# A change to a kernel

A Trainium2 kernel in raw Bass. Each change is traced through the code before it is run; then its result is given, and at the end why.

## The inputs

From the reference program:

~~~python
kernel_name = 'mk_hybrid_d1_jaxref_r8_982b76'
~~~

The reference program's inputs, by name, type and shape:

~~~text
L0_attn_a_x: float32 [4, 512, 128]
L0_attn_a_Wq: float32 [128, 128]
L0_attn_a_bq: float32 [128]
L0_attn_a_Wk: float32 [128, 128]
L0_attn_a_bk: float32 [128]
L0_attn_a_Wv: float32 [128, 128]
L0_attn_a_bv: float32 [128]
L0_attn_a_Wo: float32 [128, 128]
L0_attn_a_bo: float32 [128]
L0_attn_b_norm_g: float32 [128]
L0_attn_b_norm_b: float32 [128]
L0_attn_b_Wconcept: float32 [128, 128]
L0_attn_b_bconcept: float32 [128]
L0_attn_b_Wcg: float32 [128, 128]
L0_attn_b_bcg: float32 [128]
L0_attn_b_Wfg: float32 [64, 128]
L0_attn_b_bfg: float32 [64]
L0_attn_b_Wtg: float32 [1, 128]
L0_attn_b_btg: float32 [1]
L0_attn_b_Wband: float32 [4, 128]
L0_attn_b_bband: float32 [4]
L0_attn_b_Wsp: float32 [128, 128]
L0_attn_b_freq_importance: float32 [64]
L0_attn_b_log_decay: float32 [64]
L0_attn_b_frequencies: float32 [64]
L0_attn_b_dt: float32 [64]
L0_attn_b_Wgate: float32 [128, 128]
L0_attn_b_bgate: float32 [128]
L0_attn_b_Wfs: float32 [128, 128]
L0_attn_b_output_scale: float32 [1]
L0_attn_b_norm2_g: float32 [128]
L0_attn_b_norm2_b: float32 [128]
L0_attn_b_W1: float32 [512, 128]
L0_attn_b_b1: float32 [512]
L0_attn_b_W2: float32 [128, 512]
L0_attn_b_b2: float32 [128]
L0_ffn_W1: float32 [8, 512, 128]
L0_ffn_W2: float32 [8, 128, 512]
L0_ffn_Wr: float32 [8, 128]
~~~

## The kernel

This version passes the check below. Parts that the changes do not touch are left out, as marked.

~~~python
import math
from contextlib import ExitStack
import concourse.bass as bass
import numpy as np
from concourse import mybir
ALU = mybir.AluOpType
ACT = mybir.ActivationFunctionType
AX = mybir.AxisListType
F32 = mybir.dt.float32
BF16 = mybir.dt.bfloat16
I32 = mybir.dt.int32
U32 = mybir.dt.uint32
P = 128
B, S, D = 4, 512, 128
NT = B * S // P
# ... lines 16 to 18 left out
NE, DFF = 8, 512
FT = DFF // P
NSLOT = (2 * NT * P + NE * (P - 1)) // P
GT = TPB
NG = NT // GT
def full_tiles(groups):
    return max(0, -(-(2 * groups * GT * P - NE * (P - 1)) // P))
STAGE_GROUPS = (NG - 2, NG - 1, NG)
FIRST = (0, full_tiles(NG - 2), full_tiles(NG - 1), NSLOT)
STAGES = len(STAGE_GROUPS)
REGION = B * S + P
MW_PIECES = 4
ROW = D + 1
# ... lines 32 to 45 left out
    def __init__(self, engine, semaphore, base=0):
        self.engine, self.semaphore, self.count, self.base = engine, semaphore, 0, base
# ... lines 48 to 61 left out
    def sem(name):
        made.append(nc.alloc_semaphore(f"{tag}_{name}"))
        return made[-1]
    ctx.callback(clear)
    return sem
def bc(ap, n, at):
    shape = list(ap.shape)
    return ap.unsqueeze(at).to_broadcast(shape[:at] + [n] + shape[at:])
# ... lines 70 to 74 left out
def over_slot_tiles(engine, step, steps=NSLOT + 3, begin=0):
    for i in range(begin, UNROLLED):
        step(i, i % 4)
    with engine.Fori(UNROLLED, LOOPED, 4) as i:
        for u in range(4):
            step(i + u, u)
    for i in range(LOOPED, steps):
        step(i, i % 4)
class Router:
    def __init__(self, nc, ctx, c, mw, pads, xs_dram, s_weights):
        def sb(name, shape, dt=F32):
            return ctx.enter_context(nc.sbuf_tensor(f"r_{name}", shape, dt))
# ... lines 87 to 91 left out
        self.rows = sb("rows", [P, 2, NT, ROW])
# ... lines 93 to 100 left out
        self.before = sb("before", [P, NT + 1, NE], BF16)
        self.pos = sb("pos", [P, NT, NE])
        self.mine = sb("mine", [P, NT, 2, NE])
        self.slot = sb("slot", [P, NT, 2])
# ... lines 105 to 121 left out
    def begin(self, sem, x, bank_t, bank_r, bank_n):
# ... lines 123 to 134 left out
        self.s_lg, self.s_lgc = sem("logits"), sem("logits_copied")
        self.s_ch = sem("chosen")
        self.s_rank = sem("ranks")
        self.s_total = sem("totals")
        self.s_gap = sem("gap")
        self.s_egap = sem("exp_gap")
        self.s_gate = sem("expert_gates")
        self.s_slot = sem("slots")
        self.s_off = sem("expert_offsets")
        self.s_pads = sem("pad_offsets")
        self.s_pad = sem("pad_rows_written")
        self.s_scat = sem("scattered")
        self.chain = None
    def start(self, dve):
        self.chain = Chain(dve, self.s_chain)
        self.chain.did(dve.memset(self.taken[:, :], 0.0))
        self.chain.did(dve.memset(self.reached[:, 0:1], 0.0))
        self.chain.link(dve.memset(self.before[:, 0, :], 0.0))
    def moments(self, dve, g, tiles=range(GT)):
# ... lines 154 to 161 left out
    def rescale(self, dve, g, tiles=range(GT)):
        dve.wait_ge(self.s_rstd, g + 1)
        for t in tiles:
            n = g * GT + t
            dve.tensor_scalar(self.rows[:, 0, n, 0:D], self.x[:, n, :], self.mv[:, n, 0:1], self.rstd[:, n:n + 1],
                              ALU.subtract, ALU.mult).then_inc(self.s_xn, 1)
    def normalize(self, dve, g):
        self.rescale(dve, g)
    def highest(self, dve, g, src, k):
        ch, ts = self.chain, slice(g * GT, (g + 1) * GT)
        work, top = self.work[:, ts, :], self.top[:, k, ts]
        ch.link(dve.tensor_reduce(top, src[:, ts, :], AX.X, ALU.max))
        ch.link(dve.tensor_tensor(work, src[:, ts, :], bc(top, NE, 2), ALU.is_equal))
        ch.link(dve.tensor_tensor(work, work, bc(self.c["falling"][:, :], GT, 1), ALU.mult))
    def first_of(self, dve, g, k):
        ch, ts = self.chain, slice(g * GT, (g + 1) * GT)
        work, first = self.work[:, ts, :], self.first[:, ts]
        ch.link(dve.tensor_reduce(first, work, AX.X, ALU.max))
        ch.link(dve.tensor_tensor(self.oh[:, k, ts, :], work, bc(first, NE, 2), ALU.is_equal))
    def choice(self, dve, g, part):
        ch, ts = self.chain, slice(g * GT, (g + 1) * GT)
        if part == 0:
# ... lines 184 to 187 left out
        elif part == 1:
# ... lines 189 to 191 left out
        elif part == 2:
# ... lines 193 to 205 left out
    def first_choice(self, dve, g):
        self.choice(dve, g, 0)
        self.choice(dve, g, 1)
    def second_choice(self, dve, g):
        self.choice(dve, g, 2)
        self.choice(dve, g, 3)
# ... lines 212 to 215 left out
    def slots(self, dve, g):
        ch, ts = self.chain, slice(g * GT, (g + 1) * GT)
        dve.wait_ge(self.s_rank, g + 1)
        ch.link(dve.tensor_tensor(self.pos[:, ts, :], self.rank_sums(g).rearrange("p (t e) -> p t e", e=NE),
                                  bc(self.c["region"][:, :], GT, 1), ALU.add))
        for k in range(2):
            ch.did(dve.tensor_tensor(self.mine[:, ts, k, :], self.oh[:, k, ts, :], self.pos[:, ts, :], ALU.mult))
        ch.settle()
        ch.link(dve.tensor_reduce(self.slot[:, ts, :], self.mine[:, ts, :, :], AX.X, ALU.add))
        dve.tensor_copy(self.sloti[:, ts, :], self.slot[:, ts, :]).then_inc(self.s_slot, 1)
    def plan(self, dve, s):
# ... lines 227 to 266 left out
    def inverse_root(self, pool, g):
        ts = slice(g * GT, (g + 1) * GT)
        pool.wait_ge(self.s_mv, (g + 1) * GT)
        pool.tensor_scalar(self.std[:, ts], self.mv[:, ts, 1], EPS, None, ALU.add).then_inc(self.s_var, 1)
        pool.wait_ge(self.s_var, g + 1)
        pool.tensor_tensor(self.rstd[:, ts], self.std[:, ts], self.c["minus_half"][:, 0, :], ALU.pow).then_inc(self.s_rstd, 1)
    def copies(self, act, g):
        self.copy_T(act, g)
        self.copy_rows(act, g)
    def copy_T(self, act, g):
        act.wait_ge(self.s_t, g + 1)
        if g:
            act.wait_ge(self.s_lg, g)
        act.activation(self.xnT[:, :], self.bank_t(g), ACT.Copy).then_inc(self.s_tc, 1)
    def copy_logits(self, act, g):
        act.wait_ge(self.s_lg, g + 1)
        act.activation(self.lg[:, g * GT:(g + 1) * GT, :].rearrange("p t e -> p (t e)"), self.logit_sums(g),
                       ACT.Copy).then_inc(self.s_lgc, 1)
    def copy_rows(self, act, g):
        act.wait_ge(self.s_xn, (g + 1) * GT)
        act.activation(self.rows[:, 1, g * GT:(g + 1) * GT, 0:D], self.rows[:, 0, g * GT:(g + 1) * GT, 0:D],
# ... lines 288 to 291 left out
    def transposes(self, pe, g):
        pe.wait_ge(self.s_xn, GT * g + GT)
        if g:
            pe.wait_ge(self.s_tc, g)
        for t in range(GT):
            mm = pe.transpose(self.bank_t(g)[:, t * P:(t + 1) * P], self.rows[:, 0, GT * g + t, 0:D],
                              self.c["ident"][:, :])
        mm.then_inc(self.s_t, 1)
    def logits(self, pe, g):
        pe.wait_ge(self.s_weights, 16)
        pe.wait_ge(self.s_tc, g + 1)
        if g:
            pe.wait_ge(self.s_slot, g)
        for t in range(GT):
            mm = pe.matmul(self.logit_sums(g)[:, t * NE:(t + 1) * NE], self.xnT[:, t * P:(t + 1) * P],
                           self.mw["wr"][:, :], start=True, stop=True)
        mm.then_inc(self.s_lg, 1)
    def ranks(self, pe, g):
        flat = lambda a: a.rearrange("p a b -> p (a b)")
        pe.wait_ge(self.s_ch, g + 1)
        pe.matmul(self.rank_sums(g), self.c["before_bf"][:, :], flat(self.chosen[:, g * GT:(g + 1) * GT, :]),
                  start=True, stop=False)
        pe.matmul(self.rank_sums(g), self.c["ones_bf"][:, :], flat(self.before[:, g * GT:(g + 1) * GT, :]),
                  start=False, stop=True).then_inc(self.s_rank, 1)
    def totals(self, pe, s):
        pe.wait_ge(self.s_slot, STAGE_GROUPS[s])
        if s:
            pe.wait_ge(self.s_off, 2 * s)
        pe.matmul(self.total_sums(s), self.c["ones_bf"][:, :], self.before[:, STAGE_GROUPS[s] * GT, :], start=True,
# ... lines 321 to 327 left out
        sp.dma_start(self.xs_dram[NE * REGION:NE * REGION + NE * P, :],
                     self.pad_rows[NE * P:2 * NE * P, :]).then_inc(self.s_pad, 16)
    def rows_written(self, sp, s, pads=NE):
        if s == STAGES - 1:
            sp.wait_ge(self.s_pad, 16 * pads)
        sp.wait_ge(self.s_scat, 16 * 2 * GT * STAGE_GROUPS[s])
        sp.wait_ge(self.s_off, 2 * (s + 1))
    def numbers(self, pool):
        pool.tensor_copy(self.rows[:, :, :, D:ROW].rearrange("p k t o -> p (k t o)"),
                         self.c["row_number"][:, :]).then_inc(self.s_number, 1)
        pool.wait_ge(self.s_number, 1)
    def scatter(self, pool, g, k, tiles=range(GT)):
        pool.wait_ge(self.s_slot, g + 1)
        if k:
            pool.wait_ge(self.s_copy, g + 1)
        else:
            pool.wait_ge(self.s_xn, (g + 1) * GT)
        for t in tiles:
            n = g * GT + t
            pool.indirect_dma_start(self.xs_dram[:, :], bass.IndirectOffsetOnAxis(self.sloti[:, n, k:k + 1], 0),
                                    self.rows[:, k, n, :], None).then_inc(self.s_scat, 16)
class Experts:
    SHAPES = {"xg": ([P, 4, ROW], F32), "xgT": ([P, 2, P], F32), "w1": ([P, 2, DFF], F32), "hT": ([P, 2, DFF], F32),
              "y": ([P, 4, D], F32), "target": ([P, 4], F32), "targeti": ([P, 4], U32), "ytok": ([P, 2, NT, D], F32)}
    def __init__(self, ps, x, c, mw, router, xs_dram, ys_dram, s_weights):
        self.ps, self.x, self.c, self.mw, self.router = ps, x, c, mw, router
        self.xs_dram, self.ys_dram, self.s_weights = xs_dram, ys_dram, s_weights
    def begin(self, sem, buffers, staged):
# ... lines 356 to 370 left out
        self.s_res = [[sem(f"results_loaded{k}_{g}") for g in range(NG)] for k in range(2)]
# ... lines 372 to 383 left out
    def vector(self, dve, i, u):
        j = i
        if active(j):
            if isinstance(j, int) and j == 0:
                dve.wait_ge(self.s_weights, 16 * 2 * MW_PIECES)
            self.planned(dve, j)
            w = dve.value_load(self.router.eoff[0:1, bass.ds(j, 1)], min_val=0, max_val=(NE - 1) * DFF)
            if later(j, 2):
                dve.wait_ge(self.s_m1, j - 1)
            dve.tensor_copy(self.w1[:, u % 2, :], self.mw["w1"][:, bass.ds(w, DFF)]).then_inc(self.s_w1, 1)
        j = i - 1
        if active(j):
            q = (u - 1) % 4
            if later(j, 4):
                dve.wait_ge(self.s_y, (j - 3) * 2)
            dve.wait_ge(self.s_x, j + 1)
            dve.tensor_copy(self.target[:, q:q + 1], self.xg[:, q, D:ROW]).then_inc(self.s_tgt, 1)
        j = i - 3
        if active(j):
            q = (u - 3) % 4
            if later(j, 4):
                dve.wait_ge(self.s_st[q], (j - q) * 4)
            dve.wait_ge(self.s_tgt, j + 1)
            dve.tensor_copy(self.targeti[:, q:q + 1], self.target[:, q:q + 1]).then_inc(self.s_y, 1)
            dve.wait_ge(self.s_m2, j + 1)
            dve.tensor_copy(self.y[:, q, :], self.psY(u + 1)).then_inc(self.s_y, 1)
# ... lines 410 to 422 left out
    def tensor(self, pe, i, u):
        j = i
        if active(j):
            if isinstance(j, int) and j == 0:
                pe.wait_ge(self.s_weights, 16 * 2 * MW_PIECES)
            pe.wait_ge(self.s_xg[u], (j - u) * 4 + 16)
            if later(j, 1):
                pe.wait_ge(self.s_xc, j)
            pe.transpose(self.psX(), self.xg[:, u, 0:D], self.c["ident"][:, :]).then_inc(self.s_x, 1)
        j = i - 1
        if active(j):
            pe.wait_ge(self.s_xc, j + 1)
            pe.wait_ge(self.s_w1, j + 1)
            if later(j, 2):
                pe.wait_ge(self.s_h, j - 1)
            for f in range(FT):
                mm = pe.matmul(self.psH(u + 1)[:, f * P:(f + 1) * P], self.w1[:, (u + 1) % 2, f * P:(f + 1) * P],
                               self.xgT[:, (u + 1) % 2, :], start=True, stop=True)
            mm.then_inc(self.s_m1, 1)
        j = i - 2
        if active(j):
            self.planned(pe, j)
            w = pe.value_load(self.router.eoff[0:1, bass.ds(j, 1)], min_val=0, max_val=(NE - 1) * DFF)
            pe.wait_ge(self.s_h, j + 1)
            if later(j, 2):
                pe.wait_ge(self.s_y, (j - 1) * 2)
            for f in range(FT):
                mm = pe.matmul(self.psY(u), self.hT[:, u % 2, f * P:(f + 1) * P],
                               self.mw["w2"][:, bass.ds(w + f * P, P)], start=(f == 0), stop=(f == FT - 1))
            mm.then_inc(self.s_m2, 1)
# ... lines 453 to 489 left out
    def store(self, sp, out):
# ... lines 491 to 493 left out
        sp.wait_ge(self.s_stored, 16 * NG)
def last_experts(nc, experts, out):
    with ExitStack() as ctx:
        sem = phase_semaphores(nc, ctx, "moe1")
        experts.begin(sem, {k: ctx.enter_context(nc.sbuf_tensor(f"moe1_{k}", shape, dt))
# ... lines 499 to 522 left out
NH, DH = 16, 8
HG = 4
UNITS = B * NH // HG
GROUPS = NH // HG
MROW = 9 * DH
KROWS = MROW + 2
SLOTS = 7
# ... lines 530 to 532 left out
def attention(nc, ps, x, x_rows, c, consts, att, parts_dram, router, turns, experts, store, load_moe_weights, load_ssm_weights):
    with ExitStack() as ctx:
        def sb(name, shape, dt=F32):
            return ctx.enter_context(nc.sbuf_tensor(f"at_{name}", shape, dt))
        sem = phase_semaphores(nc, ctx, "at")
        w = {k: sb(f"w_{k}", list(v.shape)) for k, v in att.items()}
        hats = sb("hats", [P, 2, SLOTS, HG, S], BF16)
        hatq, hatk = hats[:, 0, :, :, :], hats[:, 1, :, :, :]
# ... lines 541 to 545 left out
        mT = sb("mT", [2 * HG, S], BF16)
        oT_more = sb("oT_more", [P, S])
        oT = lambda u: oT_more if u % 5 == 4 else w["rotary"][:, u % 5, :]
        rden = sb("rden", [P, NH])
# ... lines 550 to 563 left out
        part = carve(6 * S).bitcast(BF16).rearrange("p (a k i t) -> p a k i t", a=2, k=2, i=3)
# ... lines 565 to 570 left out
        s_mv, s_std, s_xn, s_t, s_xc = sem("moments"), sem("std"), sem("xn"), sem("xnT_psum"), sem("xnT_copied")
        s_pr, s_rot, s_v = sem("projected"), sem("rotated"), sem("values")
        s_full, s_p0, s_r1, s_p1, s_p2 = (sem(f"split{k}") for k in range(5))
        s_store = [sem(f"parts_stored{b}") for b in range(B)]
        s_hat = [sem(f"hat{i}") for i in range(SLOTS)]
# ... lines 576 to 584 left out
        router_bank = lambda g: bankM if g < NG - 2 else ps[:, 1, :]
        router.begin(sem, x, router_bank, router_bank, lambda s: router_bank(STAGE_GROUPS[s] - 1))
        turns.begin(sem)
        turns.later(sem)
        idle = Carver(router.rows[:, :, :, :].rearrange("p k t o -> p (k t o)"))
        angle_temp = idle.take(4 * (TPB + 1) * NF)
        bias_temp = [idle.take(TOK)[0:3, :] for k in range(2)]
        early, late_q, late_k = Carver(vall[:, :, :].rearrange("p t d -> p (t d)")), \
            Carver(hatq[:, FREED, :, :].bitcast(F32).rearrange("p s h t -> p (s h t)")), \
            Carver(hatk[:, FREED, :, :].bitcast(F32).rearrange("p s h t -> p (s h t)"))
        home = {"w1": late_q, "hT": late_q, "ytok": late_k}
        experts.begin(sem, {k: home.get(k, early).make(shape, dt) for k, (shape, dt) in Experts.SHAPES.items()}, staged=True)
# ... lines 597 to 600 left out
        NA, NB_ = len(A_CHUNKS), 10
# ... lines 602 to 604 left out
        def tail_rounds_before(u):
            b, r = u // GROUPS, 0
            if b == 0:
                return 0
# ... lines 609 to 629 stand in the diff
                pe.wait_ge(s_xn, TPB * (b + 1))
                if b >= 2:
# ... lines 632 to 646 left out
                                   w["wv"][:, :], start=True, stop=True)
                mm.then_inc(s_pr, 1)
# ... lines 649 to 655 stand in the diff
                    pe.matmul(bankA(n)[:, col:col + (t + 1) * P], hatq[0:MROW, slot, h, t * P:(t + 1) * P],
                              hatk[0:MROW, slot, h, 0:(t + 1) * P], start=True, stop=True)
# ... lines 658 to 660 left out
            def b_chunk(u, k):
                n, slot = NB_ * u + k, u % SLOTS
# ... lines 663 to 666 left out
                for h, t, bank, col in B_CHUNKS[k // 2]:
                    if bank == k % 2:
                        mm = pe.matmul(bankB(n)[:, col:col + WIDTH[t]], hatk[0:KROWS, slot, h, t * P:(t + 1) * P],
                                       hatq[0:KROWS, slot, h, t * P:S], start=True, stop=True)
                mm.then_inc(s_b, 1)
            def pv(u, t):
                b, g = u // GROUPS, u % GROUPS
# ... lines 674 to 680 left out
                for h in range(HG):
                    chunk, col = PLACE[h, t]
                    mm = pe.matmul(bankO[32 * h:32 * h + 32, t * P:S], vext[:, t, HG * g + h, :],
# ... lines 684 to 687 left out
            def max_rows(u):
                pe.wait_ge(s_mh, 2 * (u + 1))
                if u:
                    bank_m_read(("rows", u - 1))
                out = bankM.bitcast(BF16)
                for t in range(TPB):
                    mm = pe.transpose(out[0:2 * HG, t * P:(t + 1) * P],
                                      mh[:, t, :, :].rearrange("p i h -> p (i h)"), c["ident_bf"][:, :])
                mm.then_inc(s_mt, 1)
            def bank_m_read(use):
                what, n = use
                pe.wait_ge(*{"rows": (s_mc, n + 1), "tail": (s_tc, n + 1), "transposes": (router.s_tc, n + 1),
                             "logits": (router.s_lgc, n + 1), "ranks": (router.s_slot, n + 1)}[what])
            def tail(b, r):
                last, dst = b == B - 1, tail_bank(b, r)
                if r == 0:
                    pe.wait_ge(s_oc, GROUPS * (b + 1))
# ... lines 705 to 710 left out
                for t in range(TPB):
                    to = dst[:, t * P:(t + 1) * P]
                    if r < 4:
                        mm = pe.transpose(to, oT(GROUPS * b + t)[:, r * P:(r + 1) * P], c["ident"][:, :])
# ... lines 715 to 719 left out
            def route(what, group):
                {"transposes": router.transposes, "logits": router.logits, "ranks": router.ranks,
                 "totals": router.totals}[what](pe, group)
            def unread(bank, n):
                for _ in range(n):
                    pe.matmul(ps[:, bank, :].rearrange("p (k n) -> p k n", n=P), c["ident"][:, :], bc(c["ident"][:, :], TPB, 1),
# ... lines 726 to 740 left out
            for u in range(2):
                for k in range(NA):
# ... lines 743 to 748 left out
                    elif (u, k) > (0, 2):
                        pe.matmul(ps[:, 5, :].rearrange("p (k n) -> p k n", n=P), c["ident_bf"][:, :],
                                  bc(c["ident_bf"][:, :], TPB, 1), start=True, stop=True)
# ... lines 752 to 756 left out
            used = ("rows", 0)
            for u in range(UNITS):
                for j in range(NA):
# ... lines 760 to 766 left out
                    if j == 4 and u + 1 < UNITS:
                        bank_m_read(used)
                        max_rows(u + 1)
                        used = ("rows", u + 1)
                    if j % 2 and (u, k) in TAIL:
                        bank_m_read(used)
                        b, r = TAIL[u, k]
# ... lines 774 to 813 stand in the diff
            def moments(b):
                dve.wait_ge(s_x[b], 16)
# ... lines 816 to 820 left out
            def normalize(b):
                ts = slice(b * TPB, (b + 1) * TPB)
                dve.wait_ge(s_std, b + 1)
                ch.link(dve.reciprocal(rstd[:, ts], std[:, ts]))
                if b >= 2:
                    dve.wait_ge(s_t, b - 1)
                for t in range(TPB):
                    n = b * TPB + t
                    dve.tensor_scalar(xn[:, b % 2, t, :], x[:, n, :], mv[:, n, 0:1], rstd[:, n:n + 1],
                                      ALU.subtract, ALU.mult).then_inc(s_xn, 1)
# ... lines 831 to 837 left out
            def values(b):
                dve.wait_ge(s_pr, 5 * b + 5)
                dve.tensor_tensor(vall[:, b * TPB:(b + 1) * TPB, :],
                                  ps[:, 6 + b % 2, :].rearrange("p (t d) -> p t d", d=D),
                                  bc(w["bv"][:, :], TPB, 1), ALU.add).then_inc(s_v, 1)
            def rests(b):
                for k in range(2):
                    dve.wait_ge(s_full, 2 * b + k + 1)
                    dve.wait_ge(s_p0, 2 * b + k + 1)
                    if b:
                        dve.wait_ge(s_p2, 2 * (b - 1) + k + 1)
                    dve.tensor_tensor(rest[:, k, :], full[:, b % 2, k, :], part[:, b % 2, k, 0, :],
# ... lines 850 to 878 left out
            def tail(b, r):
                bank = tail_bank(b, r)
                dve.wait_ge(s_tt, 6 * b + r + 1)
                if r < 4:
# ... lines 883 to 887 left out
                    dve.reciprocal(rden[:, :], o[:, :, DH]).then_inc(s_rd, 1)
                    dve.wait_ge(s_rd, 4 * b + r + 1)
                    dve.tensor_tensor(on[:, r, :].rearrange("p (h d) -> p h d", d=DH), o[:, :, 0:DH],
                                      bc(rden[:, :], DH, 2), ALU.mult).then_inc(s_tc, 1)
# ... lines 892 to 895 left out
                    xb = x[:, b * TPB:(b + 1) * TPB, :]
                    dve.tensor_tensor(xb, bank.rearrange("p (t d) -> p t d", d=D), xb, ALU.add).then_inc(s_tc, 1)
# ... lines 898 to 904 stand in the diff
            moments(1)
            normalize(1)
# ... lines 907 to 909 left out
            moments(2)
            rests(0)
            normalize(2)
            rotate(1)
            values(1)
            moments(3)
            rests(1)
            normalize(3)
# ... lines 918 to 929 left out
            for u in range(UNITS):
                for j in range(NA):
# ... lines 932 to 936 left out
                    if j % 2 and at in ROUTE_DVE:
# ... lines 938 to 965 stand in the diff
            router.first_choice(dve, 3)
# ... lines 967 to 977 stand in the diff
        @block.scalar
        def _(act):
            for k in WQKV:
                act.dma_start(w[k][tuple([slice(None)] * len(w[k].shape))], att[k]).then_inc(s_wqkv, 16)
# ... lines 982 to 986 left out
            def copy_xnT(b):
                act.wait_ge(s_t, b + 1)
                if b >= 2:
                    act.wait_ge(s_pr, 5 * (b - 1))
# ... lines 991 to 997 stand in the diff
            def second_parts(b):
                for k in range(2):
# ... lines 1000 to 1009 stand in the diff
                    act.wait_ge(s_md, 16 * u)
                act.activation(mT[:, :], bankM.bitcast(BF16)[0:2 * HG, 0:S], ACT.Copy).then_inc(s_mc, 1)
            def place_values(b):
                if b:
                    act.wait_ge(s_pv, GROUPS * b)
# ... lines 1015 to 1017 left out
                src = vall[:, b * TPB:(b + 1) * TPB, :].rearrange("p t (h d) -> p (t h) d", d=DH)
                act.activation(vext[:, :, :, 0:DH].rearrange("p t h d -> p (t h) d"), src, ACT.Copy).then_inc(s_vx, 1)
# ... lines 1020 to 1025 left out
            def o_copy(u):
                b, g = u // GROUPS, u % GROUPS
                act.wait_ge(s_pv, u + 1)
                if u >= 5:
                    act.wait_ge(s_tt, 6 * ((u - 5) // GROUPS) + 4)
# ... lines 1031 to 1048 left out
                store(b)
            turns.dt_gate(act)
# ... lines 1051 to 1057 stand in the diff
                    act.wait_ge(s_b, n + 1)
                    if j == 0 and u >= 2:
# ... lines 1060 to 1065 left out
                    if j % 2 and at in ROUTE_ACT:
                        what, group = ROUTE_ACT[at]
                        {"copy_T": router.copy_T, "copy_rows": router.copy_rows, "copy_logits": router.copy_logits}[what](act, group)
                if u:
                    o_copy(u - 1)
                    if u % GROUPS == 0:
# ... lines 1072 to 1087 stand in the diff
            expert(7)
            expert(8)
            over_slot_tiles(act, lambda i, u: experts.scalar(act, i, u), begin=9)
# ... lines 1091 to 1093 left out
            experts.scale_first(act)
        @block.gpsimd
        def _(pool):
            def sums(b):
                for k in range(2):
                    pool.wait_ge(s_rot, 4 * b + 2 * k + 2)
                    if b >= 2:
                        pool.wait_ge(s_p0, 2 * (b - 2) + k + 1)
                        pool.wait_ge(s_r1, 2 * (b - 2) + k + 1)
# ... lines 1103 to 1109 stand in the diff
                    pool.tensor_tensor(part[:, b % 2, k, 2, :], rest[:, k, :], part[:, b % 2, k, 1, :],
                                       ALU.subtract).then_inc(s_p2, 1)
# ... lines 1112 to 1115 left out
            pool.memset(vext[:, :, :, DH:DH + 1], 1.0).then_inc(s_fill, 1)
# ... lines 1117 to 1121 left out
            for b in range(B):
                xb = x[:, b * TPB:(b + 1) * TPB, :]
                pool.tensor_tensor(xb, xb, bc(w["bo"][:, :], TPB, 1), ALU.add).then_inc(s_bo, 1)
            pool.wait_ge(s_const, 16 * (len(consts) - 1))
            pool.wait_ge(s_half, 1)
            def add_attention(b):
                xb = x[:, b * TPB:(b + 1) * TPB, :]
# ... lines 1129 to 1135 stand in the diff
                    router.rescale(pool, u // GROUPS - 1)
                for t in range(TPB):
                    pool.wait_ge(s_e, NB_ * u + (8 if t < 2 else 10))
                    chunk, col = PLACE[0, t]
                    if t == 2:
                        own = pt[:, u % 2, chunk, :].rearrange("p (h q) -> p h q", h=HG)[:, :, 0:P]
                    else:
                        own = pt[:, u % 2, 0:HG, col:col + P]
                    pool.affine_select(out=own, in_=own, compare_op=ALU.is_ge, fill=0.0, base=0,
                                       pattern=[[0, HG], [1, P]], channel_multiplier=-1).then_inc(s_causal, 1)
                if u < turns.PARTS:
                    turns.angles(pool, u, angle_temp, bias_temp)
# ... lines 1148 to 1170 stand in the diff
            router.scatter(pool, 3, 0, range(2, 4))
            expert(13)
            router.scatter(pool, 3, 1, range(0, 2))
            expert(14)
            router.scatter(pool, 3, 1, range(2, 4))
            over_slot_tiles(pool, lambda i, u: experts.results(pool, i, u), NSLOT + 4, begin=15)
            experts.add_first(pool)
        @block.sync
        def _(sp):
            def load_x(b):
                ts = slice(b * TPB, (b + 1) * TPB)
# ... lines 1182 to 1194 stand in the diff
            load_x(0)
            sp.dma_start(c["ident"][:, :], consts["ident"]).then_inc(s_ident, 16)
# ... lines 1197 to 1205 left out
            sp.wait_ge(s_one, 1)
            sp.dma_start(hatk[MROW:KROWS, :, :, :].rearrange("p s h t -> p (s h) t"),
# ... lines 1208 to 1214 stand in the diff
                if u + 1 < UNITS:
# ... lines 1216 to 1222 stand in the diff
                    load_moe_weights(sp, u - 6)
                if u == 2:
                    router.spare_tiles(sp)
            def load(i, u):
                if active(i):
                    experts.load(sp, i, u)
# ... lines 1229 to 1241 left out
            over_slot_tiles(sp, load, begin=FIRST[2])
            experts.load_results(sp)
# ... lines 1244 to 1255 left out
class Moments:
# ... lines 1257 to 1263 left out
    def moments(self, dve, src, g):
# ... lines 1265 to 1269 left out
    def inverse_root(self, pool, minus_half, g):
        ts = slice(g * TPB, (g + 1) * TPB)
        pool.wait_ge(self.s_mv, (g + 1) * TPB)
        pool.tensor_scalar(self.std[:, ts], self.mv[:, ts, 1], EPS, None, ALU.add).then_inc(self.s_std, 1)
        pool.wait_ge(self.s_std, g + 1)
        pool.tensor_tensor(self.rstd[:, ts], self.std[:, ts], minus_half, ALU.pow).then_inc(self.s_rstd, 1)
    def normalize(self, dve, dst, src, g):
        dve.wait_ge(self.s_rstd, g + 1)
        for t in range(g * TPB, (g + 1) * TPB):
            dve.tensor_scalar(dst[:, t, :], src[:, t, :], self.mv[:, t, 0:1], self.rstd[:, t:t + 1],
                              ALU.subtract, ALU.mult).then_inc(self.s_done, 1)
class Turns:
    EARLY = ("dt_row", "freq_row", "steps", "bias_rows", "fi_row", "fi_col", "log_decay")
    def __init__(self, nc, ctx, c, dram):
        def sb(name, shape, dt=F32):
            return ctx.enter_context(nc.sbuf_tensor(f"tu_{name}", shape, dt))
# ... lines 1286 to 1294 left out
    def begin(self, sem):
# ... lines 1296 to 1304 left out
    def angles(self, pool, part, temp, rows3):
# ... lines 1306 to 1313 left out
        def halves(a, hi, lo):
# ... lines 1315 to 1383 left out
def ssm(nc, ps, x, c, w, weights_loaded, tables_loaded, router, turns):
    with ExitStack() as ctx:
        def sb(name, shape, dt=F32):
            return ctx.enter_context(nc.sbuf_tensor(f"sm_{name}", shape, dt))
        sem = phase_semaphores(nc, ctx, "sm")
# ... lines 1389 to 1414 left out
        part = cut(5120, 512)
# ... lines 1416 to 1426 left out
        s_mv, s_std, s_rstd, s_xh = sem("moments"), sem("std"), sem("rstd"), sem("xh")
# ... lines 1428 to 1450 left out
        router.begin(sem, x, lambda g: ps[:, 0, :], lambda g: ps[:, 1, :], lambda s: ps[:, 2, :])
# ... lines 1452 to 1456 left out
        def _(dve):
            ch = Chain(dve, s_ch)
            def moments(b):
# ... lines 1460 to 1464 left out
            def normalize(b):
                dve.wait_ge(s_rstd, b + 1)
                if b >= 2:
                    dve.wait_ge(s_t, b - 1)
                for t in range(TPB):
                    n = b * TPB + t
                    dve.tensor_scalar(xh[:, b % 2, t, :], x[:, n, :], mv[:, n, 0:1], rstd[:, 1, n:n + 1],
                                      ALU.subtract, ALU.mult).then_inc(s_xh, 1)
# ... lines 1473 to 1476 left out
            def turn_back(b):
# ... lines 1478 to 1482 left out
                for k, m in enumerate((m1, m2)):
                    dve.tensor_tensor(m, u, bc(fgcs[:, b % 2, k, :, :], 2, 2), ALU.mult).then_inc(s_m, 1)
# ... lines 1485 to 1653 left out
        def _(pool):
# ... lines 1655 to 1680 left out
            def bias_x(b):
                pool.wait_ge(s_xh, TPB * (b + 1))
                xb = x[:, tiles(b), :]
                pool.tensor_tensor(xb, xb, bc(w["b2"][:, :], TPB, 1), ALU.add).then_inc(s_xb, 1)
# ... lines 1685 to 1975 left out
def constants():
    f = np.float32
    k = np.arange(P)
    rows = lambda a: np.ascontiguousarray(np.broadcast_to(np.asarray(a, f).reshape(1, -1), (P, np.size(a))))
# ... lines 1980 to 1988 left out
def pad_rows():
    rows = np.zeros((2 * NE * P, ROW), np.float32)
# ... lines 1991 to 2041 left out
def ssm_weights(inputs):
# ... lines 2043 to 2045 left out
    rows = lambda a: np.ascontiguousarray(np.broadcast_to(a.reshape(1, -1), (P, a.size)))
# ... lines 2047 to 2073 left out
def attention_weights(inputs):
    g = lambda name: np.asarray(inputs[f"L0_attn_a_{name}"])
    rows = lambda a: np.ascontiguousarray(np.broadcast_to(a[None, :], (P, P)))
# ... lines 2077 to 2095 left out
def whole(nc, x_dram, out_dram, pads, consts, att, ssm_w, moe_w):
    whole_of = lambda t: t[tuple([slice(None)] * len(t.shape))]
    with ExitStack() as ctx:
        ps = ctx.enter_context(nc.psum_tensor("ps", [P, 8, S], F32))
        x = ctx.enter_context(nc.sbuf_tensor("x", [P, NT, D], F32))
        mw = {k: ctx.enter_context(nc.sbuf_tensor(f"moe_{k}", list(v.shape), F32)) for k, v in moe_w.items()}
        c = place_constants(nc, ctx, consts)
        s_wr = ctx.enter_context(nc.semaphore("router_weights_loaded"))
        s_mw = ctx.enter_context(nc.semaphore("moe_weights_loaded"))
        s_sw = ctx.enter_context(nc.semaphore("ssm_weights_loaded"))
        s_tab = ctx.enter_context(nc.semaphore("ssm_tables_loaded"))
        xs = nc.dram_tensor("expert_rows", [NE * (REGION + P), ROW], F32, kind="Internal").ap()
        ys = nc.dram_tensor("expert_results", [2 * (NT + NE) * P, D], F32, kind="Internal").ap()
        parts = nc.dram_tensor("parts", [B, 2, 3, P, S], BF16, kind="Internal").ap()
        router = Router(nc, ctx, c, mw, pads, xs, s_wr)
# ... lines 2111 to 2124 left out
        experts = Experts(ps, x, c, mw, router, xs, ys, s_mw)
# ... lines 2126 to 2157 left out
~~~

## The check

Each version is built for the chip and then run in the instruction-level simulator with its race detector on. The run must end, and the outputs must be finite and agree with the reference within bounds. A version can fail by a data race, a semaphore race, a deadlock, NaN or inf, wrong values, a read of memory that it has not written, or a refusal by the build. The simulator fills memory that was never written with NaN and refuses most reads of bytes that still belong to an earlier tile.

## Change 1, to the kernel above

~~~diff
--- before.py
+++ after.py
@@ -609,21 +609,22 @@
             return 6 * (b - 1) + sum((v, k) < (u, 2) for v, k in TAIL_AT[b - 1])
         TAIL_AT = [[(5, 0), (5, 1), (5, 3), (5, 4), (6, 0), (6, 1)],
                    [(9, 0), (9, 1), (9, 3), (9, 4), (10, 0), (10, 1)],
-                   [(13, 3), (13, 4), (14, 0), (14, 1), (14, 3), (14, 4)]]
+                   [(13, 0), (13, 1), (13, 3), (13, 4), (14, 0), (14, 1)]]
         TAIL = {at: (b, r) for b, rounds in enumerate(TAIL_AT) for r, at in enumerate(rounds)}
         halves = (range(0, 2), range(2, 4))
         ROUTE_PE = {(8, 0): ("transposes", 0), (8, 3): ("logits", 0), (11, 3): ("ranks", 0),
-                    (12, 3): ("transposes", 1), (13, 0): ("logits", 1), (15, 1): ("ranks", 1), (15, 3): ("totals", 0)}
+                    (12, 0): ("transposes", 1), (12, 3): ("logits", 1), (14, 3): ("ranks", 1), (15, 0): ("totals", 0),
+                    (15, 2): ("transposes", 2), (15, 4): ("logits", 2)}
         ROUTE_ACT = {(8, 1): ("copy_T", 0), (8, 2): ("copy_rows", 0), (8, 4): ("copy_logits", 0),
-                     (12, 4): ("copy_T", 1), (13, 0): ("copy_rows", 1), (13, 1): ("copy_logits", 1)}
+                     (12, 1): ("copy_T", 1), (12, 2): ("copy_rows", 1), (12, 4): ("copy_logits", 1), (15, 3): ("copy_T", 2)}
         ROUTE_DVE = {(6, 4): ("moments", 0, halves[0]), (7, 0): ("moments", 0, halves[1]),
-                     (10, 2): ("choice", 0, 0), (10, 3): ("choice", 0, 1), (11, 1): ("choice", 0, 2),
-                     (11, 2): ("choice", 0, 3), (12, 0): ("slots", 0),
+                     (9, 2): ("choice", 0, 0), (10, 2): ("choice", 0, 1), (10, 3): ("choice", 0, 2),
+                     (11, 1): ("choice", 0, 3), (11, 4): ("slots", 0),
                      (10, 4): ("moments", 1, halves[0]), (11, 0): ("moments", 1, halves[1]),
-                     (13, 2): ("choice", 1, 0), (14, 2): ("choice", 1, 1), (14, 4): ("choice", 1, 2),
-                     (15, 0): ("choice", 1, 3), (15, 2): ("slots", 1),
-                     (15, 3): ("moments", 2, halves[0]), (15, 4): ("moments", 2, halves[1])}
-        SCATTERS = {12: (0, 0), 13: (0, 1)}
+                     (13, 2): ("choice", 1, 0), (14, 0): ("choice", 1, 1), (14, 1): ("choice", 1, 2),
+                     (14, 2): ("choice", 1, 3), (14, 3): ("moments", 2, range(GT)), (14, 4): ("slots", 1),
+                     (15, 0): ("plan", 0), (15, 1): ("rescale", 2)}
+        SCATTERS = {12: (0, 0), 13: (0, 1), 14: (1, 0), 15: (1, 1)}
         @block.tensor
         def _(pe):
             def transposed(b):
@@ -649,7 +650,7 @@
             def a_chunk(u, k):
                 n, slot = NA * u + k, u % SLOTS
                 if k == 0:
-                    pe.wait_ge(s_hat[slot], 96 * (u // SLOTS + 1))
+                    pe.wait_ge(s_hat[slot], 32 * (u // SLOTS + 1))
                 if n >= 3:
                     pe.wait_ge(s_ar, n - 2)
                 for h, t, col in A_CHUNKS[k]:
@@ -774,40 +775,38 @@
                         tail(b, r)
                         used = ("tail", 6 * b + r)
                     if j % 2 and (u, k) in ROUTE_PE:
-                        bank_m_read(used)
-                        used = ROUTE_PE[u, k]
-                        route(*used)
+                        what, group = ROUTE_PE[u, k]
+                        if group < NG - 2 and what != "totals":
+                            bank_m_read(used)
+                            used = (what, group)
+                        route(what, group)
             def expert(i):
                 experts.tensor(pe, i, i % 4)
             for t in range(TPB):
                 pv(UNITS - 1, t)
             tail(B - 1, 0)
             tail(B - 1, 1)
-            router.transposes(pe, 2)
+            router.ranks(pe, 2)
             tail(B - 1, 2)
             tail(B - 1, 3)
             expert(0)
-            router.logits(pe, 2)
             tail(B - 1, 4)
             expert(1)
             tail(B - 1, 5)
-            expert(2)
-            expert(3)
-            router.ranks(pe, 2)
-            expert(4)
             router.totals(pe, 1)
-            expert(5)
+            for i in range(2, 6):
+                expert(i)
             pe.wait_ge(router.s_off, 4)
             router.transposes(pe, 3)
             expert(6)
             router.logits(pe, 3)
-            expert(7)
-            expert(8)
-            expert(9)
+            for i in range(7, 10):
+                expert(i)
             router.ranks(pe, 3)
             expert(10)
+            expert(11)
             router.totals(pe, 2)
-            over_slot_tiles(pe, lambda i, u: experts.tensor(pe, i, u), begin=11)
+            over_slot_tiles(pe, lambda i, u: experts.tensor(pe, i, u), begin=12)
         @block.vector
         def _(dve):
             ch = Chain(dve, s_chain)
@@ -898,7 +897,8 @@
             def route(what, group, *which):
                 if what == "moments":
                     dve.wait_ge(s_add, group + 1)
-                {"moments": router.moments, "choice": router.choice, "slots": router.slots}[what](dve, group, *which)
+                {"moments": router.moments, "rescale": router.rescale, "choice": router.choice, "slots": router.slots,
+                 "plan": router.plan}[what](dve, group, *which)
             dve.memset(c["eps"][:, :], EPS).then_inc(s_eps, 1)
             moments(0)
             normalize(0)
@@ -938,28 +938,26 @@
                         route(*ROUTE_DVE[at])
                 if u + 2 < UNITS:
                     negate(u + 2)
-            router.plan(dve, 0)
             def expert(i):
                 experts.vector(dve, i, i % 4)
-            router.normalize(dve, 2)
+            router.first_choice(dve, 2)
+            router.second_choice(dve, 2)
             tail(B - 1, 0)
             tail(B - 1, 1)
+            router.slots(dve, 2)
             tail(B - 1, 2)
             tail(B - 1, 3)
             expert(0)
-            router.first_choice(dve, 2)
             tail(B - 1, 4)
             expert(1)
-            router.second_choice(dve, 2)
             tail(B - 1, 5)
-            expert(2)
             dve.wait_ge(s_tc, 6 * B)
             router.moments(dve, 3)
+            expert(2)
+            router.plan(dve, 1)
             expert(3)
-            router.slots(dve, 2)
             expert(4)
             router.normalize(dve, 3)
-            router.plan(dve, 1)
             expert(5)
             expert(6)
             router.read_logits(dve, 3)
@@ -967,11 +965,12 @@
             expert(7)
             router.second_choice(dve, 3)
             expert(8)
+            expert(9)
             router.slots(dve, 3)
-            expert(9)
+            expert(10)
+            expert(11)
             router.plan(dve, 2)
-            expert(10)
-            over_slot_tiles(dve, lambda i, u: experts.vector(dve, i, u), begin=11)
+            over_slot_tiles(dve, lambda i, u: experts.vector(dve, i, u), begin=12)
             router.gates(dve)
             turns.vector_setup(dve)
             experts.add_second(dve)
@@ -991,7 +990,7 @@
                 act.activation(xnT[:, b % 2, :], ps[:, b % 2, :], ACT.Copy).then_inc(s_xc, 1)
             def first_parts(b):
                 if b >= 2:
-                    act.wait_ge(s_store[b - 2], 32)
+                    act.wait_ge(s_store[b - 2], 64)
                 for k in range(2):
                     act.wait_ge(s_full, 2 * b + k + 1)
                     act.activation(part[:, b % 2, k, 0, :], full[:, b % 2, k, :], ACT.Copy).then_inc(s_p0, 1)
@@ -1000,10 +999,12 @@
                     act.wait_ge(s_r1, 2 * b + k + 1)
                     act.activation(part[:, b % 2, k, 1, :], rest[:, k, :], ACT.Copy).then_inc(s_p1, 1)
             def store(b):
-                for k in range(2):
-                    act.wait_ge(s_p2, 2 * b + k + 1)
-                    act.dma_start(parts_dram[b, k].rearrange("i p t -> p i t"),
-                                  part[:, b % 2, k, :, :]).then_inc(s_store[b], 16)
+                by_d = parts_dram[b, 0].rearrange("i p t -> (i p) t").rearrange("(d i h) t -> i d h t", i=3, h=NH)
+                for i in range(3):
+                    act.wait_ge((s_p0, s_p1, s_p2)[i], 2 * b + 1)
+                    act.dma_start(by_d[i], part[:, b % 2, 0, i, :]).then_inc(s_store[b], 16)
+                act.wait_ge(s_p2, 2 * b + 2)
+                act.dma_start(parts_dram[b, 1].rearrange("i p t -> p i t"), part[:, b % 2, 1, :, :]).then_inc(s_store[b], 16)
             def rows_copy(u):
                 act.wait_ge(s_mt, u + 1)
                 if u:
@@ -1051,7 +1052,7 @@
             rows_copy(0)
             place_values(0)
             for b in (2, 3):
-                act.wait_ge(s_store[b], 32)
+                act.wait_ge(s_store[b], 64)
             for u in range(UNITS):
                 for j in range(NB_):
                     n, at = NB_ * u + j, (u, j // 2)
@@ -1072,16 +1073,11 @@
                         place_values(u // GROUPS)
             def expert(i):
                 experts.scalar(act, i, i % 4)
+            router.copy_logits(act, 2)
             o_copy(UNITS - 1)
-            router.copy_T(act, 2)
-            expert(0)
-            router.copy_logits(act, 2)
-            expert(1)
             router.copy_rows(act, 2)
-            expert(2)
-            expert(3)
-            expert(4)
-            expert(5)
+            for i in range(6):
+                expert(i)
             router.copy_T(act, 3)
             expert(6)
             router.copy_rows(act, 3)
@@ -1103,7 +1099,7 @@
                     pool.tensor_tensor(full[:, b % 2, k, :], rot[:, k, 0, :], rot[:, k, 1, :], ALU.add).then_inc(s_full, 1)
             def third_parts(b):
                 if b >= 2:
-                    pool.wait_ge(s_store[b - 2], 32)
+                    pool.wait_ge(s_store[b - 2], 64)
                 for k in range(2):
                     pool.wait_ge(s_p1, 2 * b + k + 1)
                     pool.wait_ge(s_r1, 2 * b + k + 1)
@@ -1129,7 +1125,7 @@
                 pool.wait_ge(s_tc, 6 * (b + 1))
                 pool.tensor_tensor(xb, xb, on[:, :, :], ALU.add).then_inc(s_add, 1)
             for u in range(UNITS):
-                if u in (6, 10, 15):
+                if u in (6, 10, 14):
                     add_attention(u // GROUPS - 1)
                 if u in (7, 11):
                     router.inverse_root(pool, u // GROUPS - 1)
@@ -1148,23 +1144,18 @@
                 if u == turns.PARTS:
                     pool.wait_ge(turns.s_made, 1)
                     router.numbers(pool)
+                if u == 14:
+                    router.inverse_root(pool, 2)
                 if u in SCATTERS:
                     router.scatter(pool, *SCATTERS[u])
-            router.scatter(pool, 1, 0)
-            router.inverse_root(pool, 2)
-            router.scatter(pool, 1, 1)
             def expert(i):
                 experts.results(pool, i, i % 4)
+            router.scatter(pool, 2, 0)
             expert(4)
-            router.scatter(pool, 2, 0, range(0, 2))
             expert(5)
-            router.scatter(pool, 2, 0, range(2, 4))
+            router.scatter(pool, 2, 1)
             router.inverse_root(pool, 3)
-            expert(6)
-            router.scatter(pool, 2, 1, range(0, 2))
-            expert(7)
-            router.scatter(pool, 2, 1, range(2, 4))
-            for i in range(8, 12):
+            for i in range(6, 12):
                 expert(i)
             router.scatter(pool, 3, 0, range(0, 2))
             expert(12)
@@ -1182,13 +1173,11 @@
                 sp.dma_start(x[:, ts, :], x_rows[:, ts, :]).then_inc(s_x[b], 16)
             def load_hats(u):
                 b, g, slot = u // GROUPS, u % GROUPS, u % SLOTS
-                of = lambda k, p: parts_dram[b, k, p].rearrange("(d h) t -> d h t", h=NH)[:, HG * g:HG * (g + 1), :]
-                for i in range(3):
-                    rows = slice(3 * i * DH, 3 * (i + 1) * DH)
-                    sp.dma_start(hatq[rows, slot, :, :], bc(of(0, i), 3, 0)).then_inc(s_hat[slot], 16)
-                    sp.dma_start(hatk[rows, slot, :, :],
-                                 parts_dram[b, 1].rearrange("i (d h) t -> i d h t", h=NH)[:, :, HG * g:HG * (g + 1), :]
-                                 ).then_inc(s_hat[slot], 16)
+                heads = slice(HG * g, HG * (g + 1))
+                q = parts_dram[b, 0].rearrange("i p t -> (i p) t").rearrange("(n h) t -> n h t", h=NH)[:, heads, :]
+                k = parts_dram[b, 1].rearrange("i p t -> (i p) t").rearrange("(n h) t -> n h t", h=NH)[:, heads, :]
+                sp.dma_start(hatq[0:MROW, slot, :, :], bc(q, 3, 0)).then_inc(s_hat[slot], 16)
+                sp.dma_start(hatk[0:MROW, slot, :, :], bc(k, 3, 1)).then_inc(s_hat[slot], 16)
             def max_row(u):
                 sp.wait_ge(s_mc, u + 1)
                 sp.dma_start(hatq[MROW:KROWS, u % SLOTS, :, :], mT[:, :]).then_inc(s_md, 16)
@@ -1208,7 +1197,7 @@
                          bc(c["one_rows"][:, :], SLOTS * HG, 1)).then_inc(s_ones, 16)
             for u in range(SLOTS):
                 if u % GROUPS == 0:
-                    sp.wait_ge(s_store[u // GROUPS], 32)
+                    sp.wait_ge(s_store[u // GROUPS], 64)
                 load_hats(u)
             max_row(0)
             for u in range(UNITS):
@@ -1216,7 +1205,7 @@
                     max_row(u + 1)
                 if u and u + SLOTS - 1 < UNITS:
                     n = u + SLOTS - 1
-                    sp.wait_ge(s_store[n // GROUPS], 32)
+                    sp.wait_ge(s_store[n // GROUPS], 64)
                     sp.wait_ge(s_b, NB_ * u)
                     load_hats(n)
                 if 0 <= u - 6 < 2 * MW_PIECES:
~~~

### Trace

**Step 1. Hunks in order.**
- TAIL_AT[2] moves to (13,0)..(14,1). ROUTE_PE, ROUTE_ACT and ROUTE_DVE move groups 0 and 1 earlier and bring group 2, totals 0, plan 0 and rescale 2 into the loop. SCATTERS gains 14:(1,0) and 15:(1,1).
- `a_chunk` waits `s_hat[slot]` for 32 per use, formerly 96.
- PE: `bank_m_read` is skipped for group 2 and for totals. After the loop, ranks 2 comes before tail 2, and totals 1 before expert 2.
- DVE: choice 2 comes first, slots 2 follows tail 1, plan 1 follows expert 2, and the loop begins at 12.
- ACT and Pool: `s_store` waits become 64. `store` issues four DMAs, with q laid out (d i h).
- ACT after the loop: copy_logits 2, o_copy, copy_rows 2, then experts 0..5.
- Pool: add_attention(2) and inverse_root(2) run at u=14. After the loop: scatter(2,0), expert 4, expert 5, scatter(2,1), inverse_root 3, experts 6..11.
- SP: `load_hats` issues two DMAs, and `s_store` waits become 64.

**Step 2. Do the split products still pair up?** `by_d[i]` puts q part i, dimension d, head h at DRAM row 48d+16i+h. With `(n h)` and h of 16, n = 3d+i. `bc(q, 3, 0)` puts it at hatq rows 24r+3d+i, r=0..2. k stays in (i d h) order, so n = 8j+d, and `bc(k, 3, 1)` gives hatk rows 3n+r = 24j+3d+r. Row 24j+3d+i therefore multiplies q part i by k part j at the same d. All nine pairs occur once over 72 = MROW rows, so the values hold.

**Step 3. Counts.** Two DMAs give 32 per slot use. The second use of slot 0 is u=7, which waits 64. The stores make 3+1 DMAs, 64 per batch, and every printed `s_store` wait is 64. Part i with k=0 is guarded by `(s_p0, s_p1, s_p2)[i]` at 2b+1, which is that part's k=0 increment. Refilling `part` at b+2 waits 64. These counts agree.

**Step 4. bankM in units 11 to 15.** Ranks 0 goes at (11,3), and slots 0 on DVE at (11,4) reads it. Transposes 1 at (12,0) waits ("ranks",0), `s_slot` 1. max_rows(13) waits router `s_tc` 2, supplied by ACT at (12,1). Logits 1 at (12,3) waits `s_mc` 14, and tail at (13,0) waits `s_lgc` 2 from ACT (12,4). This matches group 0's spacing at (8,0)..(9,0). Ranks 1 at (14,3) waits `s_mc` 16 and `s_ch` 2, from DVE choice part 3 at (14,2). Totals 0 at (15,0) skips `bank_m_read`, but its own `pe.wait_ge(self.s_slot, STAGE_GROUPS[s])` is `s_slot` 2, the very condition ("ranks",1) would ask. The skip loses nothing.

**Step 5. Does any engine wait in a circle at units 13 to 15?** Tail(2,0) needs `s_oc` 12, from o_copy(11) at the end of ACT's unit 12. The last round is at (14,1), giving `s_tc` 18. Pool's add_attention(2) at u=14 needs that and gives `s_add` 3. DVE moments 2 at (14,3) gives `s_mv` 12. Pool inverse_root(2), after its causal masks of unit 14, gives `s_rstd` 3. DVE rescale at (15,1) gives `s_xn` 12, PE transposes at (15,2) follow, then ACT copy_T at (15,3) and PE logits at (15,4). Pool's scatter(1,0) at u=14 waits `s_slot` 2 from DVE (14,4), which needs ranks at PE (14,3). Unit 15's masks are only needed by pv(15), after the loop. The printed lines show no cycle.

**Step 6. Is ps[:, 1, :] free at (15,2)?** Bank definitions are left out. A-chunks run two units ahead, so none is issued in units 14 and 15. If bank 1 is one of the three A banks, its DVE readers precede rescale 2 in DVE order, and PE waits `s_xn` 12. This stays unproved, though nothing printed contradicts it.

**Step 7. Expert phase.** PE totals 1 waits `s_slot` 3 and `s_off` 2, both given by earlier DVE work. Plan 1 follows DVE expert 2. PE's `s_off` 4 after expert 5 is thus reachable, and it protects total sums 1 before transposes 3. DVE normalize 3 needs `s_rstd` 4. Pool reaches it after experts 4 and 5, which DVE expert 4 and PE expert 3 appear able to serve (the body of `results` is left out). No cycle appears.

**Step 8. The shared semaphore `s_scat`.** Each scatter DMA adds 16 to it: `.then_inc(self.s_scat, 16)`. SP's stage 0 waits `sp.wait_ge(self.s_scat, 16 * 2 * GT * STAGE_GROUPS[s])` = 16·2·4·2 = 256. That means groups 0 and 1, both k. May group 2's DMAs add to it before the wait has passed?

In the old code Pool ran scatter(1,1), then `expert(4)`, then scatter(2,0). Slots 2 also needed ranks 2, which PE issued after expert 3. PE expert 0 waits `s_xg[0]`, a load that follows SP's stage 0 wait. So group 2 could not start until 256 had been met.

Now Pool runs scatter(1,1) at u=15 and then `router.scatter(pool, 2, 0)` directly. Its waits are `s_slot` 3 and `s_xn` 12. `s_slot` 3 comes from DVE slots 2, placed before DVE expert 0, fed by `router.ranks(pe, 2)`, placed before PE expert 0. `s_xn` 12 comes from DVE (15,1). None of these passes through SP's load or any xg arrival.

So up to 4·16 = 64 increments of group 2 can be in flight with those of scatter(1,1). For example, 240 from complete DMAs, 15 from the last group 1 DMA and 1 from a group 2 DMA reach 256 while one share of a group 1 row tile has not landed. The Trainium skill's DMA page says exactly this of two DMAs in flight on one semaphore, and that being on one queue does not order completions.

**Step 9. The same question at stage 1.** The wait is 384, and group 3 scatters need `s_slot` 4. Slots 3 need ranks 3, which PE issues after `expert(9)`. Tile 9 is the first of stage 1, since full_tiles(2) = ceil(1032/128) = 9, so its xg load follows the 384 wait. That one stays guarded, which throws the missing guard at stage 0 into relief.

**Step 10. Weighing.** Layout, counts and bankM hold. The bank 1 timing rests on unseen lines and looks sound. The finding is step 8: SP's wait for 256 can be met by increments of scatter(2,0), with nothing in the printed code ordering them after it. The DRAM read of `expert_rows` that depends on it is a consequence, so the semaphore fault should be reported first. The forecast is a semaphore race; the remaining doubt is whether the detector treats Pool's DMAs as completing in order.

Verdict before the run: it fails with a semaphore race (chance of passing: 24 in 100).

### Result

The version failed with a semaphore race.

~~~text
SemaphoreRace: Pool (I-6491) increments semaphore 181:at_scattered from 256 to 272 and is not ordered after SP (I-6854)'s wait for it >= 256, which can be met by Pool (I-6405) (incremented it to 16), Pool (I-6408) (incremented it to 32), Pool (I-6411) (incremented it to 48), Pool (I-6414) (incremented it to 64), Pool (I-6427) (incremented it to 80), Pool (I-6430) (incremented it to 96), Pool (I-6433) (incremented it to 112), Pool (I-6436) (incremented it to 128), Pool (I-6455) (incremented it to 144), Pool (I-6458) (incremented it to 160), Pool (I-6461) (incremented it to 176), Pool (I-6464) (incremented it to 192), Pool (I-6477) (incremented it to 208), Pool (I-6480) (incremented it to 224), Pool (I-6483) (incremented it to 240), Pool (I-6486) (incremented it to 256) and also by Pool (I-6408) (incremented it to 32), Pool (I-6411) (incremented it to 48), Pool (I-6414) (incremented it to 
~~~

## Trying a fix

Step 8 found this fault: Pool (I-6491) is the first increment of `router.scatter(pool, 2, 0)`, 256 to 272, unordered against SP (I-6854)'s wait for 256. The printed message is cut. A Pool wait for the counted increments supplies the missing order; stage 1 needs none, by step 9.

~~~diff
--- before.py
+++ after.py
@@ -1151,4 +1151,5 @@
             def expert(i):
                 experts.results(pool, i, i % 4)
+            pool.wait_ge(router.s_scat, 16 * 2 * GT * STAGE_GROUPS[0])
             router.scatter(pool, 2, 0)
             expert(4)
~~~

Pool issues group 2 only after all sixteen DMAs of groups 0 and 1 have completed, so every later increment is ordered after those that SP's 256 counts. The wait needs only DMAs that Pool has already issued, so it adds no circle and no space. The remaining risk is a second fault in left-out lines, such as the use of bank 1 or of the freed buffers, that this race hid. Chance of passing: 83 in 100.

The patched version passed the check.

The run confirms that the added order removes the reported race and that no further fault shows in the simulator; the patched version was not run on a chip. The patch cures the fault: group 2's increments now follow all sixteen that SP's 256 counts. It gives up the overlap of scatter(2,0) with the unfinished DMAs of groups 0 and 1, and keeps every line of the change.

## Why change 1 failed

The deciding rule is the one in the Trainium skill's DMA page: two DMAs in flight on one semaphore can pass its wait before the earlier has landed. Before the change, PE reached ranks 2 only after `expert(3)`, and PE's `expert(0)` waits for `s_xg[0]`, likely loaded behind the 256 wait (the lines of `load` are left out). After the change `router.ranks(pe, 2)` stands before PE's `expert(0)`, and Pool has no expert between scatter(1,1) and scatter(2,0), so scatter(2,0)'s DMAs no longer depend on that load. A chip could thus load rows of `expert_rows` not yet written (not run).

The trace in hindsight. The forecast was right, and by the real cause. Step 8 decided it, and step 9 holds as well. Step 1 has a slip that does not matter to the verdict: it says that the change brings group 2 and totals 0 into the loop, but the kernel before already had `(15, 3): ("totals", 0)` in ROUTE_PE and the moments of group 2 at (15, 3) and (15, 4) in ROUTE_DVE, so these only moved earlier. It also says that the route tables move group 0 earlier, which is true only of ROUTE_DVE; its entries in ROUTE_PE and ROUTE_ACT are unchanged. The result settles step 10's doubt, "whether the detector treats Pool's DMAs as completing in order": it does not, since it begins a second set that can meet the wait without the first DMA's increment. Step 6 rested on left-out bank definitions, step 7 on the unseen body of `results`, and the load order in steps 8 and 9, on which the fix also relies for stage 1, partly on left-out lines. The message says nothing on the bank question; the patched version keeps those lines and passed.

To carry over. When a change moves DMAs earlier that increment a semaphore shared by several stages, check that the first DMA of the next stage still depends on something behind the wait for the previous stage's count, or on the completion of the DMAs counted there; issue order on one queue does not supply that.
